# A change to a kernel

A Trainium2 kernel in raw Bass. Each change is traced through the code before it is run; then its result is given, and at the end why.

## The inputs

The reference program's inputs, by name, type and shape:

~~~text
x: float32 [64, 128, 256]
adj: int32 [64, 128, 128]
L0_gnn_attn_w: float32 [3, 512]
L0_gnn_attn_b: float32 [3]
L0_gnn_W1: float32 [3, 256, 1024]
L0_gnn_b1: float32 [3, 1024]
L0_gnn_W2: float32 [3, 1024, 256]
L0_gnn_b2: float32 [3, 256]
L0_gnn_g1: float32 [3, 256]
L0_gnn_beta1: float32 [3, 256]
L0_gnn_g2: float32 [3, 256]
L0_gnn_beta2: float32 [3, 256]
L1_gnn_W: float32 [256, 256]
L1_gnn_a: float32 [512, 1]
L2_gnn_weights: float32 [2, 256, 256]
L2_gnn_bias: float32 [16, 256]
L3_gnn_W: float32 [256, 256]
L3_gnn_b: float32 [256]
L3_gnn_attn: float32 [256, 256]
~~~

## The kernel

This version passes the check below. Parts that the changes do not touch are left out, as marked.

~~~python
import concourse.bass as bass
from concourse import mybir
from contextlib import ExitStack
F32, F16, BF16, I32 = mybir.dt.float32, mybir.dt.float16, mybir.dt.bfloat16, mybir.dt.int32
ALU, ACT, AX = mybir.AluOpType, mybir.ActivationFunctionType, mybir.AxisListType
B, N, D = 64, 128, 256
G = 4
NG = B // G
T = G * N
L = 3
KD = D // 128
H = 4 * D
KH = H // 128
STEPS = L * NG
LAST = STEPS - NG
EPS = 1e-5
SLOPE = 0.2
# ... lines 18 to 24 stand in the diff
WAR_STEP = LAST + 5
AW3_STEP = LAST + 7
# ... lines 27 to 29 left out
def networks(nc, xs, xin, adji2, x2_in, adj2_in, ident, half, bank, x, adj, attn_w, attn_b, w1, b1_down, w2, b2, g1, beta1, g2, beta2, g1_down, beta1_down, w1g, a1g, w2g, bias, w3, w3_out, b3, b3_down, attn3, out):
    ctx = ExitStack()
    with ctx:
        def sb(name, shape, dt=F32):
            return ctx.enter_context(nc.sbuf_tensor(name, shape, dt))
        def sem(name):
            return ctx.enter_context(nc.semaphore(name))
        mask = sb("mask", [128, NG, G, N], BF16)
# ... lines 38 to 43 left out
        g1b = sb("g1b", [128, L, D])
        betab = sb("betab", [128, L, D])
        g2b = sb("g2b", [128, L, D])
        beta2b = sb("beta2b", [128, L, D])
# ... lines 48 to 50 left out
        gt = sb("gt", [128, 2, KH, T], F16)
        stage = gt[:, :, :, :].rearrange("p a k t -> p (a k t)").bitcast(F32)
        ht = [sb(f"ht_{i}", [128, 2, KD, T], F16) for i in range(2)]
        z = sb("z", [128, G, D])
        z2 = sb("z2", [128, G, D])
# ... lines 56 to 63 stand in the diff
                for t in (z, z2)]
        late = xin[:, :, :, :].rearrange("p b g d -> p b (g d)")
        late_adj = adji2[:, 0, :, :]
        late_edge = adji2[:, 1, 0:2, :].rearrange("p g n -> p (g n)").bitcast(BF16).rearrange("p (g n) -> p g n", g=G)
        off_diag = adji2[:, 1, 2, 0:N // 2].bitcast(BF16)
# ... lines 69 to 74 left out
        st1 = sb("st1", [128, G, 6])
        mv1 = sb("mv1", [128, G, 2])
# ... lines 77 to 82 stand in the diff
        rstd2 = sb("rstd2", [128, G])
        st3 = sb("st3", [128, G, 6])
# ... lines 85 to 89 left out
        def region(t, parts, dt=F32):
            flat_ = t[:, 0:L - 1, :, :].rearrange("p l k h -> p (l k h)")
            return flat_ if dt == F16 else flat_.bitcast(dt)
# ... lines 93 to 96 left out
        room0, room1, room2, room3 = (region(t, F32) for t in (w1h, w1l, w2h, w2l))
# ... lines 98 to 103 left out
        b3m = room1[:, 640:768].bitcast(BF16)
        onesb = room1[:, 768:832].bitcast(BF16)
        identb = room1[:, 832:896].bitcast(BF16)
        pick = room1[:, 896:960].bitcast(BF16).rearrange("p (q m) -> p q m", q=4)
        lab = room1[:, 960:1472].bitcast(BF16).rearrange("p (b g n) -> p b g n", b=2, g=G)
        labt = room1[:, 1472:1728].bitcast(BF16)
        cnt = room1[:, 1728:1984].bitcast(BF16)
# ... lines 111 to 114 left out
        wm2 = aggt.rearrange("p k t -> p (k t)").rearrange("p (w k o) -> p w k o", w=2, k=KD)
        wo, wat, aw3 = (room3[:, 512 * i:512 * (i + 1)].rearrange("p (k o) -> p k o", k=KD) for i in range(3))
        ab2 = room3[:, 1536:2048].rearrange("p (a d) -> p a d", a=2)
        spare = aw[:, 0:L - 1, :].rearrange("p l d -> p (l d)")
        r2 = spare.rearrange("p (g d) -> p g d", g=G)
        bias0, bias1, bias2, bs0 = (spare[:, D * i:D * (i + 1)] for i in range(4))
# ... lines 121 to 127 stand in the diff
        hidden = whole(gt).bitcast(F32)
        u3t, qt = (hidden[:, 1024 * i:1024 * (i + 1)].rearrange("p (k t) -> p k t", k=KD) for i in range(2))
        hh, eb = (hidden[:, 1024 * i:1024 * (i + 1)].rearrange("p (g d) -> p g d", g=G) for i in range(2, 4))
        posb = whole(ht[0]).bitcast(F32).rearrange("p (g d) -> p g d", g=G)
        vb, ptb = (whole(ht[1]).bitcast(F32)[:, 512 * i:512 * (i + 1)].rearrange("p (g n) -> p g n", g=G)
# ... lines 133 to 160 left out
        agg = bank[5:7]
# ... lines 162 to 200 left out
        agg_ready = sem("agg_ready")
        ln1_chain = sem("ln1_chain")
# ... lines 203 to 212 stand in the diff
        gh_done = sem("gh_done")
        gelu_done = sem("gelu_done")
# ... lines 215 to 242 left out
        front_in = sem("front_in")
# ... lines 244 to 248 left out
        wa_ready, war_turned, war_done = sem("wa_ready"), sem("war_turned"), sem("war_done")
# ... lines 250 to 287 left out
        def there(s):
            return not isinstance(s, int) or 0 <= s < STEPS
# ... lines 290 to 311 left out
        def _(eng):
            def load_x(g, b):
                eng.dma_start(xs[:, g, :, :], x[g].rearrange("g n d -> n g d")).then_inc(x_in[b], 16)
# ... lines 315 to 324 left out
            eng.sem_inc(x_ready, 1)
# ... lines 326 to 335 left out
            for g in range(1, NG):
                eng.wait_ge(x_in[g % 2], 16 * (g // 2 + 1))
                eng.sem_inc(x_ready, 1)
# ... lines 339 to 350 left out
            eng.wait_ge(late_mask_done, NG - NG_FIRST)
# ... lines 352 to 359 left out
            with eng.Fori(NG, STEPS) as s:
                eng.wait_ge(x_stored, s - (NG - 1))
                eng.sem_inc(x_ready, 1)
# ... lines 363 to 371 left out
            eng.dma_start(ab2, a1g.partition_broadcast(128)).then_inc(front_in, 16)
# ... lines 373 to 393 left out
            for b in range(2):
                eng.wait_ge(out_done[b], 16 * NG // 2)
        @block.gpsimd
        def _(eng):
            eng.memset(ident[:, :], 0.0).then_inc(init_chain, 1)
            eng.memset(half[:, :], -0.5).then_inc(const_ready, 1)
            eng.wait_ge(init_chain, 1)
            eng.affine_select(out=ident[:, :], in_=ident[:, :], compare_op=ALU.not_equal, fill=1.0,
# ... lines 402 to 404 left out
            eng.tensor_scalar(off_diag[:, :], ident[:, :], 1.0, FAR, ALU.subtract, ALU.mult).then_inc(init_chain, 1)
# ... lines 406 to 409 left out
            def wide(t, l):
                return t[:, l, :].unsqueeze(1).to_broadcast([128, G, D])
# ... lines 412 to 422 stand in the diff
                eng.wait_ge(hb_chain, s + 2)
                eng.tensor_tensor(out=hb[:, own, :, :], in0=hb[:, own, :, :], in1=wide(betab, l), op=ALU.add)\
                   .then_inc(hb_ready, 1)
            def gain2(s, l):
                slot = slot_of(s)
                eng.wait_ge(z2_ready, s + 1)
                eng.tensor_tensor(out=xs[:, slot, :, :], in0=z2[:, :, :], in1=wide(g2b, l), op=ALU.mult)\
                   .then_inc(x_chain, 1)
                eng.wait_ge(x_chain, s + 1)
                eng.tensor_tensor(out=xs[:, slot, :, :], in0=xs[:, slot, :, :], in1=wide(beta2b, l), op=ALU.add)\
                   .then_inc(x_stored, 1)
            def enter(s, b):
                if there(s):
                    eng.wait_ge(x_stored, s + 1)
                    eng.wait_ge(x2_in[b], 16 * ((s - LAST) // 2 + 1) if isinstance(s, int) else ((s - LAST >> 1) + 1) * 16)
# ... lines 438 to 440 left out
            def root3(s):
                if there(s):
                    n = s - LAST
                    eng.wait_ge(var3_ready, n + 1)
                    wait(eng, u1_ready, n)
                    eng.tensor_scalar(ve3[:, :], mv3[:, :, 1], EPS, None, ALU.add).then_inc(root3_chain, 1)
                    eng.tensor_scalar(minus3[:, :], mv3[:, :, 0], -1.0, None, ALU.mult).then_inc(root3_chain, 1)
# ... lines 448 to 452 left out
            def late_low_half(p):
                high, low, _ = halves_of(p)
                eng.wait_ge(late_high, p + 1)
                eng.tensor_tensor(out=low, in0=late[:, p % 2, :], in1=high, op=ALU.subtract).then_inc(late_low, 1)
# ... lines 457 to 461 left out
            def mask_scores(s):
                if there(s):
                    eng.wait_ge(bent, s + 1)
                    if isinstance(s, int) and s < NG_FIRST:
                        eng.wait_ge(mask_chain, 2 * s + 2)
                    eng.tensor_tensor(out=v[:, :, :], in0=v[:, :, :], in1=mask[:, slot_of(s), :, :], op=ALU.add)\
                       .then_inc(masked, 1)
            def step(t, own, masks=False, piece=None, ends=False):
# ... lines 470 to 473 left out
                if piece is not None:
# ... lines 475 to 496 stand in the diff
                eng.memset(pick[:, :, :], 0.0).then_inc(pick_chain, 1)
                eng.tensor_copy(identb[:, :], ident[:, :]).then_inc(const2_ready, 1)
# ... lines 499 to 504 left out
            def outer_root(n, s, shift=False):
                if inside(s):
                    eng.wait_ge(n.var_ready, s + 1)
                    wait(eng, n.done, s)
                    eng.tensor_scalar(n.ve[:, :], n.mv[:, :, 1], EPS, None, ALU.add).then_inc(n.root_chain, 1)
                    if shift:
                        eng.tensor_scalar(n.drop[:, :], n.mv[:, :, 0], -1.0, None, ALU.mult).then_inc(n.root_chain, 1)
# ... lines 512 to 518 left out
            def mark(s, b):
                if inside(s):
                    eng.wait_ge(adj2_in[b], 16 * (s // 2 + 1))
                    wait(eng, bsc, s - 3)
                    eng.tensor_scalar(mk[:, s & 3, :, :], adji2[:, b, :, :], 0.0, -3e38, ALU.is_equal, ALU.mult)\
                       .then_inc(mk_ready, 1)
            def name_labels(s, b):
                if inside(s):
                    eng.wait_ge(adj2_in[b], 16 * (s // 2 + 1))
                    wait(eng, lab_turned, s - 1)
# ... lines 529 to 575 left out
        def _(eng):
# ... lines 577 to 588 left out
            def first_down_halves():
                eng.wait_ge(w_in[1], 16)
                eng.activation(w2h[:, 0, :, :].rearrange("p k h -> p (k h)"), stage[:, KD * H:2 * KD * H],
                               ACT.Copy, scale=WS).then_inc(w_used, 1)
            def late_high_half(p):
# ... lines 594 to 597 left out
                eng.activation(late[:, p % 2, :], late[:, p % 2, :], ACT.Copy, scale=scale).then_inc(late_scaled, 1)
                eng.wait_ge(late_scaled, p + 1)
                eng.activation(high, late[:, p % 2, :], ACT.Copy).then_inc(late_high, 1)
            def late_edges(n):
                eng.wait_ge(late_adj_in, 16 * (n + 1))
                wait(eng, late_mask_done, n)
# ... lines 604 to 622 left out
            def pt_copy(s):
                if there(s):
                    eng.wait_ge(pt_ready, s + 1)
                    eng.activation(pts[:, :, :].rearrange("p g n -> p (g n)"), sp[:, :], ACT.Copy)\
                       .then_inc(pt_copied, 1)
            def norm1(s):
                if there(s):
                    eng.wait_ge(drop1_ready, s + 1)
                    for g in range(G):
# ... lines 632 to 642 stand in the diff
                    eng.activation(gt[:, 0, m, :], hid[HID[m]][:, :], ACT.Gelu, scale=1.0 / WS,
                                   bias=b1c[:, l, m:m + 1]).then_inc(gh_done, 1)
                    eng.activation(hid[HID[m]][:, :], hid[HID[m]][:, :], ACT.Gelu, scale=1.0 / WS,
                                   bias=b1c[:, l, m:m + 1]).then_inc(gelu_done, 1)
            def norm3(s):
                if there(s):
# ... lines 649 to 651 left out
                    for g in range(G):
                        ins = eng.activation(xs[:, slot, g, :], xs[:, slot, g, :], ACT.Identity, scale=rstd3[:, g:g + 1],
                                             bias=drop3[:, g:g + 1])
                    ins.then_inc(u1_ready, 1)
            def banks_out(s, banks, ready, dst, done, bias_col=None):
                if inside(s):
                    for k in range(2):
                        eng.wait_ge(ready, 2 * s + k + 1)
                        if bias_col is None:
                            eng.activation(dst(k), banks[k][:, :], ACT.Copy).then_inc(done, 1)
# ... lines 662 to 664 left out
            def one_out(s, src, ready, dst, done):
                if inside(s):
                    eng.wait_ge(ready, s + 1)
                    eng.activation(dst, src, ACT.Copy).then_inc(done, 1)
            def outer_bend(s):
                if inside(s):
                    eng.wait_ge(fspread, s + 1)
                    eng.wait_ge(si2_ready, s + 1)
                    wait(eng, fturn, s)
# ... lines 674 to 684 left out
            def grown(s, banks, agg_ready, ri, ri_ready, e, e_ready, e_read):
                if inside(s):
                    eng.wait_ge(ri_ready, s + 1)
                    wait(eng, e_read, s)
# ... lines 689 to 692 left out
            def kept(s, banks, ri, pos, pos_ready, pos_read):
                if inside(s):
                    wait(eng, pos_read, s)
# ... lines 696 to 698 left out
            def normed(s, n, src, dst, readers):
                if inside(s):
                    eng.wait_ge(n.shift_ready, s + 1)
                    for reader, count in readers:
                        wait(eng, reader, count)
# ... lines 704 to 754 left out
            def step(t, own, edges=None, piece=None, ends=False):
                l = layer(t) if there(t) else 0
                if isinstance(t, int) and t == 0:
                    eng.wait_ge(b1_ready, 1)
                if isinstance(t, int) and t == NG:
                    eng.wait_ge(b1_ready, 1 + 2 * KD)
                fronts = isinstance(t, int) and STEPS - 2 <= t < STEPS
                for m in range(KH):
# ... lines 763 to 765 left out
                    if m == 1 and ends:
                        norm3(t - 3)
                    if m == 1 and piece is not None:
                        late_high_half(piece)
# ... lines 770 to 778 stand in the diff
                        first_front(t, m)
            def spread_weights():
                eng.wait_ge(war_turned, 1)
                eng.activation(war.rearrange("p a k f -> p (a k f)"), agg[0][:, :], ACT.Copy).then_inc(war_done, 1)
            def first_product():
                for k in range(KD):
                    eng.wait_ge(aw3_ready, k + 1)
                    eng.activation(aw3[:, k, :], agg[k][:, 0:D], ACT.Copy).then_inc(aw3_done, 1)
# ... lines 787 to 812 left out
        def _(eng):
            def spread(s):
                if there(s):
                    eng.wait_ge(cols_done, 2 * G * (s + 1))
                    wait(eng, pt_copied, s)
                    for g in range(G):
                        ins = eng.transpose(sp[:, g * N:(g + 1) * N],
                                            sij[:, G + g:G + g + 1].to_broadcast([128, 128]), ident[:, :])
                    ins.then_inc(spread_ready, 1)
            def turn(s):
                if there(s):
                    eng.wait_ge(exp_done, s + 1)
                    for g in range(G):
                        ins = eng.transpose(sp[:, g * N:(g + 1) * N], v[:, g, :], ident[:, :])
                    ins.then_inc(pt_ready, 1)
            def gather(s):
# ... lines 829 to 835 stand in the diff
            def shift():
                eng.wait_ge(cut_in, 16 * 3)
# ... lines 838 to 842 left out
                ins.then_inc(shift_ready, 1)
# ... lines 844 to 866 stand in the diff
                        for w, a in ((w1h, 0), (w1h, 1), (w1l, 0)):
                            ins = eng.matmul(hid[HID[m]][:, :], w[:, l, k, m * 128:(m + 1) * 128], ht[own][:, a, k, :],
# ... lines 869 to 871 left out
            def down(t, l, k):
                if there(t):
                    eng.wait_ge(gl_done, KH * t + k + 1)
                    for g in range(G):
                        if k == 0 and g % 2 == 0:
                            wait(eng, ff_read, 2 * (t - 1) + g // 2 + 1)
                        for a, w in ((0, w2h), (0, w2l), (1, w2h)):
                            ins = eng.matmul(pair(ff, g), gt[:, a, k, g * N:(g + 1) * N], w[:, l, k, :],
# ... lines 880 to 891 left out
            def turn_probs(s, src, src_ready, bank_, turned, bank_free, free_count):
                if inside(s):
                    eng.wait_ge(src_ready, s + 1)
                    wait(eng, bank_free, free_count)
# ... lines 896 to 907 left out
            def spread_across(s):
                if inside(s):
                    eng.wait_ge(ec_ready, 2 * G * (s + 1))
                    eng.wait_ge(mk_ready, s + 1)
                    wait(eng, labt_done, s)
# ... lines 913 to 943 left out
            def count(s):
                if inside(s):
                    if s == 0:
                        eng.wait_ge(ff_read, 2 * STEPS)
                    wait(eng, qt_done, 2 * s)
# ... lines 949 to 977 left out
            def values(s):
                if inside(s):
                    if s == 0:
                        eng.wait_ge(fpos, 1)
                    wait(eng, bpos, s)
# ... lines 983 to 989 left out
            def back_scores(s):
                if inside(s):
                    if s == 0:
                        eng.wait_ge(labt_done, 2)
                    wait(eng, bturn_done, s)
# ... lines 995 to 1010 left out
            def first_product():
                eng.wait_ge(back_in, 16 * 5)
                for o in range(KD):
                    for k in range(KD):
                        ins = eng.matmul(agg[o][:, 0:D], wat[:, k, o * 128:(o + 1) * 128], wo[:, k, :],
                                         start=(k == 0), stop=(k == KD - 1))
                    ins.then_inc(aw3_ready, 1)
            def second_product():
                for o in range(KD):
                    for k in range(KD):
                        eng.matmul(agg[o][:, 0:D], wo[:, k, o * 128:(o + 1) * 128], aw3[:, k, :],
                                   start=(k == 0), stop=(k == KD - 1))
                    for k in range(KD):
                        ins = eng.matmul(agg[o][:, D:D + 1], aw3[:, k, o * 128:(o + 1) * 128], bc[:, k:k + 1],
                                         start=(k == 0), stop=(k == KD - 1))
                ins.then_inc(mq_ready, 1)
# ... lines 1027 to 1036 stand in the diff
                    eng.wait_ge(war_done, 1)
                if t == AW3_STEP + 1:
# ... lines 1039 to 1043 left out
            def first_front(t, m):
                if t == STEPS - 2 and m == 1:
                    eng.wait_ge(const2_ready, 3)
                    eng.wait_ge(pt_copied, STEPS)
                    spread_across(0)
# ... lines 1049 to 1055 stand in the diff
                if t == STEPS - 1 and m == 5:
                    eng.wait_ge(fturn_done, 1)
                    spread_across(1)
            def step(t, own):
                l = layer(t) if there(t) else 0
                before = layer(t - 1) if there(t - 1) else 0
                if isinstance(t, int) and t == 0:
                    eng.wait_ge(w_split, KD)
                for m in range(KH):
                    up(t, l, own, m)
                    if m == 0:
                        if isinstance(t, int):
                            set_up_read(t)
                        if isinstance(t, int) and 1 <= t <= 2 * KD:
                            eng.wait_ge(b1_ready, t + 1)
                        gather(t + 1)
                    if m == 2:
# ... lines 1073 to 1080 stand in the diff
                            late_shift(t)
                        if isinstance(t, int):
                            set_up(t)
                    if isinstance(t, int) and STEPS - 2 <= t < STEPS:
                        first_front(t, m)
                    if isinstance(t, int) and t == 0 and m == BEHIND:
# ... lines 1087 to 1120 left out
        def _(eng):
            def up_low_halves():
                for k in range(KD):
                    eng.wait_ge(w_used, k + 1)
                    eng.scalar_tensor_tensor(out=w1l[:, 0, k, :], in0=stage[:, H * k:H * (k + 1)],
                                             scalar=g1c[:, 0, k:k + 1], in1=w1h[:, 0, k, :],
                                             op0=ALU.mult, op1=ALU.subtract).then_inc(w_split, 1)
            def down_low_halves():
                eng.wait_ge(w_used, KD + 1)
                eng.scalar_tensor_tensor(out=w2l[:, 0, :, :].rearrange("p k h -> p (k h)"),
                                         in0=stage[:, KD * H:2 * KD * H], scalar=WS,
                                         in1=w2h[:, 0, :, :].rearrange("p k h -> p (k h)"),
                                         op0=ALU.mult, op1=ALU.subtract).then_inc(w_split, 1)
# ... lines 1134 to 1155 left out
            def cols(s):
                if there(s):
# ... lines 1158 to 1163 stand in the diff
                            eng.scalar_tensor_tensor(out=junk[:, a, :], in0=xs[:, slot, g, :], scalar=1.0,
                                                     in1=aw[:, l, a * D:(a + 1) * D], op0=ALU.mult, op1=ALU.mult,
                                                     accum_out=sij[:, a * G + g:a * G + g + 1]).then_inc(cols_done, 1)
                    eng.wait_ge(cols_done, 2 * G * (s + 1))
                    eng.tensor_scalar(si[:, :], sij[:, 0:G],
                                      ab[:, l:l + 1] if isinstance(l, int) else ab[:, bass.ds(l, 1)], 1.0 - SLOPE,
                                      ALU.add, ALU.mult).then_inc(si_ready, 1)
            def scores(s):
                if there(s):
                    eng.wait_ge(masked, s + 1)
                    eng.scalar_tensor_tensor(out=v[:, :, :], in0=sp[:, :].rearrange("p (g n) -> p g n", g=G),
                                             scalar=SLOPE, in1=v[:, :, :], op0=ALU.mult, op1=ALU.add)\
# ... lines 1176 to 1192 left out
                eng.wait_ge(chain, base + 2 * G + 2)
                eng.tensor_scalar(ve[:, G - 1:G], mv[:, G - 1:G, 1], EPS, None, ALU.add).then_inc(var_ready, 1)
# ... lines 1195 to 1201 stand in the diff
                        eng.scalar_tensor_tensor(out=z[:, g, :], in0=pair(agg, g), scalar=rinv[:, g:g + 1],
                                                 in1=xs[:, slot_of(s), g, :], op0=ALU.mult, op1=ALU.add)\
# ... lines 1204 to 1221 stand in the diff
                    eng.tensor_tensor(out=gt[:, 1, m, :], in0=hid[HID[m]][:, :], in1=gt[:, 0, m, :], op=ALU.subtract)\
                       .then_inc(gl_done, 1)
            def residual2(t, own):
                if there(t):
                    eng.wait_ge(hb_ready, t + 1)
                    wait(eng, x_chain, t)
                    for i in range(2):
                        eng.wait_ge(ff_ready, 2 * t + i + 1)
                        eng.scalar_tensor_tensor(out=z2[:, 2 * i:2 * i + 2, :].rearrange("p g d -> p (g d)"),
                                                 in0=ff[i][:, :], scalar=1.0 / WS,
                                                 in1=hb[:, own, 2 * i:2 * i + 2, :].rearrange("p g d -> p (g d)"),
                                                 op0=ALU.mult, op1=ALU.add).then_inc(ff_read, 1)
# ... lines 1234 to 1249 left out
            def moments3(s):
                if there(s):
# ... lines 1252 to 1255 left out
                    wait(eng, drop3_ready, n)
                    for g in range(G):
                        if g:
                            eng.wait_ge(ln3_chain, base + g)
                        eng.bn_stats(st3[:, g, :], xs[:, slot, g, :]).then_inc(ln3_chain, 1)
# ... lines 1261 to 1265 left out
            def norm2_end(t):
                if there(t):
                    eng.wait_ge(rstd2_ready, t + 1)
                    for g in range(G):
                        ins = eng.tensor_scalar(z2[:, g, :], z2[:, g, :], mv2[:, g, 0:1], rstd2[:, g:g + 1],
                                                ALU.subtract, ALU.mult)
                    ins.then_inc(z2_ready, 1)
            def outer_moments(s, n, src, ready, per=1, shared=False):
                if inside(s):
                    base = (G + 1) * s
                    for g in range(G):
# ... lines 1277 to 1281 left out
                        if g == 0:
                            wait(eng, n.shift_ready if shared else n.rstd_ready, s)
# ... lines 1284 to 1291 left out
            def normed(s, n, src, dst, readers=()):
                if inside(s):
                    eng.wait_ge(n.rstd_ready, s + 1)
                    for reader, count in readers:
                        wait(eng, reader, count)
                    for g in range(G):
                        ins = eng.tensor_scalar(dst[:, g, :], src(g), n.mv[:, g, 0:1], n.rstd[:, g:g + 1],
                                                ALU.subtract, ALU.mult)
                    ins.then_inc(n.done, 1)
            def hots(s, part):
                if inside(s):
                    eng.wait_ge(labt_done, s + 1)
                    wait(eng, cnt_ready, s)
                    for l in range(4 * part, 4 * part + 4):
                        ins = eng.tensor_scalar(hot[:, l, :], labt[:, :], float(l), None, ALU.is_equal)
                    ins.then_inc(hot_ready, 1)
            def outer_cols(s, graphs=range(G)):
                if inside(s):
                    wait(eng, fbent, s)
                    wait(eng, fspread, s)
                    for g in graphs:
                        for a in range(2):
                            wait(eng, ec_ready, 2 * G * s + 2 * g + a - 1)
                            eng.scalar_tensor_tensor(out=junk[:, a, :], in0=xs[:, s, g, :], scalar=1.0,
                                                     in1=war[:, a, :, :].rearrange("p k f -> p (k f)"),
                                                     op0=ALU.mult, op1=ALU.mult,
                                                     accum_out=ec[:, a * G + g:a * G + g + 1]).then_inc(ec_ready, 1)
                    if G - 1 not in graphs:
                        return
                    eng.wait_ge(ec_ready, 2 * G * (s + 1))
                    eng.tensor_scalar(si2[:, :], ec[:, 0:G], 1.0 - SLOPE, None, ALU.mult).then_inc(si2_ready, 1)
            def front_scores(s):
                if inside(s):
                    eng.wait_ge(fbent, s + 1)
                    eng.scalar_tensor_tensor(out=vf[:, :, :], in0=fs(s)[:, :].rearrange("p (g n) -> p g n", g=G),
                                             scalar=SLOPE, in1=vf[:, :, :], op0=ALU.mult, op1=ALU.add)\
# ... lines 1328 to 1352 left out
            def capped(s, e, e_ready, base, dst, sum_ready, readers=()):
                if inside(s):
                    eng.wait_ge(e_ready, s + 1)
                    for reader, count in readers:
                        wait(eng, reader, count)
# ... lines 1358 to 1385 left out
            def dots():
                eng.wait_ge(front_in, 32)
                for k in range(KD):
                    for a in range(2):
                        c = KD * k + a
                        wait(eng, wa_ready, c - 1)
# ... lines 1392 to 1394 left out
            def parts(src, rest1, rest2, first, second, dst, rows, n):
                eng.tensor_scalar(first, src, 1.0, None, ALU.mult).then_inc(made, 1)
                eng.wait_ge(made, n + 1)
                eng.tensor_tensor(out=rest1, in0=src, in1=first, op=ALU.subtract).then_inc(made, 1)
                eng.wait_ge(made, n + 2)
                eng.tensor_scalar(second, rest1, 1.0, None, ALU.mult).then_inc(made, 1)
                eng.tensor_scalar(dst, first, rows[0], None, ALU.mult).then_inc(made, 1)
                eng.wait_ge(made, n + 4)
                eng.tensor_tensor(out=rest2, in0=rest1, in1=second, op=ALU.subtract).then_inc(made, 1)
# ... lines 1404 to 1408 left out
            def middle():
                eng.tensor_tensor(out=flat(wm), in0=wm2[:, 0, :, :].rearrange("p k o -> p (k o)"),
                                  in1=wm2[:, 1, :, :].rearrange("p k o -> p (k o)"), op=ALU.add).then_inc(made, 1)
                eng.tensor_reduce(row[:, :], ident[:, :].rearrange("p (c a q) -> p a c q", c=4, q=4), AX.XY, ALU.add)\
                   .then_inc(made, 1)
                eng.wait_ge(made, 2)
                for k in range(KD):
                    ins = eng.scalar_tensor_tensor(out=wm[:, k, k * 128:(k + 1) * 128], in0=ident[:, :], scalar=2.0,
                                                   in1=wm[:, k, k * 128:(k + 1) * 128], op0=ALU.mult, op1=ALU.add)
                ins.then_inc(made, 1)
            def queries_out():
                eng.wait_ge(mq_ready, 1)
                for o in range(KD):
                    eng.tensor_scalar(mq[:, o, :], agg[o][:, 0:D], 1.0, None, ALU.mult)
                    ins = eng.tensor_scalar(cq[:, o:o + 1], agg[o][:, D:D + 1], 1.0, None, ALU.mult)
                ins.then_inc(mq_done, 1)
            def set_up(t):
                if t == WAR_STEP - 1:
                    dots()
                    eng.wait_ge(wa_ready, 2 * KD)
                if t == WAR_STEP + 2:
                    eng.wait_ge(mid_in, 16 * 13)
                    middle()
                if t == WAR_STEP + 3:
                    parts(bias0, bias1, bias2, part0, part1, biasm, [row[:, a:a + 1] for a in range(3)], 3)
                if t == WAR_STEP + 4:
                    eng.wait_ge(back_in, 16 * 5)
                    parts(bs0, bs1, bs2, bpart0, bpart1, b3m, [ident[:, a:a + 1] for a in range(3)], 10)
                if t == MQ_STEP + 1:
                    queries_out()
            def step(t, own, ends=False):
                fronts = isinstance(t, int) and t >= STEPS - 3
                if not isinstance(t, int) or t > 0:
                    gelu_low(t - 1, KH - 1)
                if fronts and t == STEPS - 1:
                    outer_cols(1)
                if isinstance(t, int) and 1 <= t <= 2 * KD:
                    shift(t, piece_place(t - 1)[0], agg[0])
                if isinstance(t, int) and t == 1:
                    eng.wait_ge(more_cols_in, 16)
                if not isinstance(t, int) or t >= 0:
# ... lines 1450 to 1452 left out
                gelu_low(t, 0)
# ... lines 1454 to 1464 stand in the diff
                if fronts and t == STEPS - 2:
                    front_scores(0)
# ... lines 1467 to 1475 stand in the diff
                if fronts:
# ... lines 1477 to 1486 stand in the diff
                    hots(0, 1)
# ... lines 1488 to 1492 left out
                if fronts and t == STEPS - 2:
                    largest(0)
            def first_cols(t, q):
                if t == STEPS - 3:
                    outer_cols(0, [q])
                if t == STEPS - 2 and q == 0:
                    hots(0, 2)
                if t == STEPS - 1 and q == 0:
                    hots(0, 3)
                if t == STEPS - 1 and q == 1:
                    capped(0, ef, fexpd, xs[:, 0, :, :], r2, fsum)
# ... lines 1504 to 1513 left out
            eng.tensor_scalar(g1c[:, :, :], g1c[:, :, :], WS, None, ALU.mult).then_inc(g1c_ready, 1)
# ... lines 1515 to 1534 left out
def wait(eng, sem, value):
    if not isinstance(value, int) or value > 0:
        eng.wait_ge(sem, value)
def layer(s):
    return s // NG if isinstance(s, int) else (s >> (NG.bit_length() - 1)).with_bounds(min_val=0, max_val=L - 1)
# ... lines 1540 to 1542 left out
def build(nc, x, adj, first, others, out):
    with (
        nc.sbuf_tensor("xs", [128, NG, G, D], F32) as xs,
        nc.sbuf_tensor("xin", [128, 2, G, D], F32) as xin,
        nc.sbuf_tensor("adji", [128, 2, G, N], I32) as adji,
        nc.sbuf_tensor("ident", [128, 128], F32) as ident,
        nc.sbuf_tensor("half", [128, G], F32) as half,
        ExitStack() as ctx,
    ):
        bank = [ctx.enter_context(nc.psum_tensor(f"bank{i}", [128, T], F32)) for i in range(8)]
# ... lines 1553 to 1586 left out
~~~

## The check

Each version is built for the chip and then run in the instruction-level simulator with its race detector on. The run must end, and the outputs must be finite and agree with the reference within bounds. A version can fail by a data race, a semaphore race, a deadlock, NaN or inf, wrong values, a read of memory that it has not written, or a refusal by the build. The simulator fills memory that was never written with NaN and refuses most reads of bytes that still belong to an earlier tile.

## Change 1, to the kernel above

~~~diff
--- before.py
+++ after.py
@@ -18,7 +18,7 @@
 FAR = 9e15
 WS = 64.0
 HB = 3
-HID = (0, 1, 0, 2, 1, 0, 2, 1)
+HID = (0, 1, 2, 0, 1, 2, 0, 1)
 BEHIND = 3
 NG_FIRST = 4
 PIECES = 4 * (L - 1)
@@ -56,8 +56,10 @@
         hb = sb("hb", [128, 2, G, D])
         v = sb("v", [128, G, N])
         pts = sb("pts", [128, G, N])
-        junk = sb("junk", [128, 2, D])
-        edge = sb("edge", [128, G, N])
+        zh = sb("zh", [128, 2, KD, G, 128], F16)
+        junk = zh[:, 0, :, :, :].rearrange("p k g n -> p (k g n)").bitcast(F32).rearrange("p (a d) -> p a d", a=2)
+        edge = mask[:, NG - 2:NG, :, :].rearrange("p s g n -> p (s g n)").bitcast(F32)\
+            .rearrange("p (g n) -> p g n", g=G)
         junk_b2 = ht[1][:, :, :, :].rearrange("p a k t -> p (a k t)").bitcast(F32)[:, 0:L * D]\
             .rearrange("p (l d) -> p l d", l=L)
         adji = [t[:, :, :].rearrange("p g d -> p (g d)").rearrange("p (b g n) -> p b g n", b=2, g=G).bitcast(I32)
@@ -77,6 +79,7 @@
         ve1 = sb("ve1", [128, G])
         rstd1 = sb("rstd1", [128, G])
         drop1 = sb("drop1", [128, G])
+        minus1 = sb("minus1", [128, G])
         st2 = sb("st2", [128, G, 6])
         mv2 = sb("mv2", [128, G, 2])
         ve2 = sb("ve2", [128, G])
@@ -121,7 +124,7 @@
         vf, left, ptf, last = (t[:, 0:L - 1, :].rearrange("p l d -> p (l d)") for t in (g1b, betab, g2b, beta2b))
         vf, left, ptf = (t.rearrange("p (g n) -> p g n", g=G) for t in (vf, left, ptf))
         bs1, bs2 = last[:, 0:D], last[:, D:2 * D]
-        part0, part1, bpart0, bpart1 = (edge[:, i, :].bitcast(BF16) for i in range(4))
+        part0, part1, bpart0, bpart1 = (room1[:, 1472 + 128 * i:1600 + 128 * i].bitcast(BF16) for i in range(4))
         hot = mask[:, :, :, :].rearrange("p s g n -> p s (g n)")
         u2t = z[:, :, :].rearrange("p g d -> p (g d)").rearrange("p (k t) -> p k t", k=KD)
         u3 = [hb[:, i, :, :] for i in range(2)]
@@ -203,10 +206,12 @@
         var1_ready = sem("var1_ready")
         rstd1_ready = sem("rstd1_ready")
         drop1_ready = sem("drop1_ready")
+        minus1_ready = sem("minus1_ready")
         z_ready = sem("z_ready")
-        ht_ready = sem("ht_ready")
+        zl_ready = sem("zl_ready")
+        ht_in = sem("ht_in")
+        ht_go = sem("ht_go")
         hth_done = sem("hth_done")
-        htl_done = sem("htl_done")
         hb_chain = sem("hb_chain")
         hb_ready = sem("hb_ready")
         hid_ready = sem("hid_ready")
@@ -412,11 +417,17 @@
             def root(var_ready, rstd_ready, ve, rstd, s):
                 eng.wait_ge(var_ready, s + 1)
                 eng.tensor_tensor(out=rstd[:, :], in0=ve[:, :], in1=half[:, :], op=ALU.pow).then_inc(rstd_ready, 1)
+            def drop(s):
+                eng.tensor_scalar(minus1[:, :], mv1[:, :, 0], -1.0, None, ALU.mult).then_inc(minus1_ready, 1)
+                eng.wait_ge(minus1_ready, s + 1)
+                eng.wait_ge(rstd1_ready, s + 1)
+                eng.tensor_tensor(out=drop1[:, :], in0=minus1[:, :], in1=rstd1[:, :], op=ALU.mult)\
+                   .then_inc(drop1_ready, 1)
             def gain1(s, l, own):
                 if isinstance(s, int) and s == 0:
                     gains()
                     eng.wait_ge(hb_chain, 1)
-                eng.wait_ge(z_ready, s + 1)
+                eng.wait_ge(zl_ready, s + 1)
                 wait(eng, ff_read, 2 * (s - 1))
                 eng.tensor_tensor(out=hb[:, own, :, :], in0=z[:, :, :], in1=wide(g1b, l), op=ALU.mult)\
                    .then_inc(hb_chain, 1)
@@ -475,22 +486,18 @@
                     late_low_half(piece)
                 if there(t + 1):
                     root(var1_ready, rstd1_ready, ve1, rstd1, t + 1)
+                    drop(t + 1)
                 mask_scores(t + 2)
                 if ends:
                     enter(t - 2, own)
                 if there(t - 1):
                     root(var2_ready, rstd2_ready, ve2, rstd2, t - 1)
+                if there(t - 1):
+                    gain2(t - 1, layer(t - 1))
+                if there(t + 1):
+                    gain1(t + 1, layer(t + 1), 1 - own)
                 if ends:
-                    if there(t - 1):
-                        gain2(t - 1, layer(t - 1))
-                    if there(t + 1):
-                        gain1(t + 1, layer(t + 1), 1 - own)
                     root3(t - 2)
-                else:
-                    if there(t + 1):
-                        gain1(t + 1, layer(t + 1), 1 - own)
-                    if there(t - 1):
-                        gain2(t - 1, layer(t - 1))
             def constants():
                 eng.wait_ge(ff_ready, 2 * LAST)
                 eng.memset(bias0, 0.0).then_inc(zero_ready, 1)
@@ -632,11 +639,18 @@
                         ins = eng.activation(z[:, g, :], z[:, g, :], ACT.Identity, scale=rstd1[:, g:g + 1],
                                              bias=drop1[:, g:g + 1])
                     ins.then_inc(z_ready, 1)
-            def heads(s, own):
-                if there(s):
-                    for k in range(KD):
-                        eng.wait_ge(ht_ready, KD * s + k + 1)
-                        eng.activation(ht[own][:, 0, k, :], agg[k][:, :], ACT.Copy).then_inc(hth_done, 1)
+            def heads(s):
+                if there(s):
+                    eng.wait_ge(z_ready, s + 1)
+                    eng.activation(zh[:, 0, :, :, :].rearrange("p k g n -> p g k n"),
+                                   z[:, :, :].rearrange("p g (k n) -> p g k n", k=KD), ACT.Copy).then_inc(hth_done, 1)
+            def turn_heads(s, own):
+                if there(s):
+                    eng.wait_ge(zl_ready, s + 1)
+                    eng.sem_inc(ht_go, 1)
+                    eng.dma_start_transpose(ht[own][:, :, :, :].rearrange("p a k (g n) -> p (a k g) n", n=N),
+                                            zh[:, :, :, :, :].rearrange("p a k g n -> p (a k g n)"))\
+                       .then_inc(ht_in, 16)
             def gelu(t, l, m):
                 if there(t):
                     eng.wait_ge(hid_ready, KH * t + m + 1)
@@ -770,9 +784,10 @@
                     if m == 2:
                         bend(t + 2)
                         norm1(t + 1)
+                        heads(t + 1)
                     if m == 4:
-                        heads(t + 1, 1 - own)
                         exps(t + 2)
+                        turn_heads(t + 1, 1 - own)
                     if m == 6:
                         pt_copy(t + 2)
                     if fronts:
@@ -829,7 +844,7 @@
                 if there(s):
                     eng.wait_ge(pt_copied, s + 1)
                     eng.wait_ge(x_ready, s + 1)
-                    wait(eng, htl_done, KD * s)
+                    wait(eng, ln1_chain, (2 * G + 2) * (s - 1) + G)
                     for g in range(G):
                         eng.matmul(pair(agg, g), pts[:, g, :], xs[:, slot_of(s), g, :], start=True, stop=True)\
                            .then_inc(agg_ready, 1)
@@ -844,23 +859,15 @@
             def late_shift(p):
                 l, _, k = piece_place(p)
                 eng.wait_ge(late_in[p % 2], 16 * (p // 2 + 1))
-                eng.wait_ge(htl_done, KD * (p + 2))
+                eng.wait_ge(ln1_chain, (2 * G + 2) * (p + 1) + G)
                 for m in range(KH):
                     ins = eng.matmul(agg[0][:, m:m + 1], late[:, k, 128 * m:128 * (m + 1)], beta1c[:, l, k:k + 1],
                                      start=True, stop=True)
                 ins.then_inc(shift_ready, 1)
-            def heads(s):
-                if there(s):
-                    eng.wait_ge(z_ready, s + 1)
-                    for k in range(KD):
-                        for g in range(G):
-                            ins = eng.transpose(agg[k][:, g * N:(g + 1) * N], z[:, g, k * 128:(k + 1) * 128],
-                                                ident[:, :])
-                        ins.then_inc(ht_ready, 1)
             def up(t, l, own, m):
                 if there(t):
                     if m == 0:
-                        eng.wait_ge(htl_done, KD * (t + 1))
+                        eng.wait_ge(ht_in, 16 * (t + 1))
                     wait(eng, gl_done, KH * t + reuse(m))
                     n = 0
                     for k in range(KD):
@@ -1027,10 +1034,10 @@
             def set_up(t):
                 if t == LABEL_STEP:
                     eng.wait_ge(const2_ready, 3)
-                    eng.wait_ge(htl_done, KD * (t + 2))
+                    eng.wait_ge(ln1_chain, (2 * G + 2) * (t + 1) + G)
                     turn_labels(0, 0)
                 if t in (WAR_STEP, AW3_STEP, MQ_STEP):
-                    eng.wait_ge(htl_done, KD * (t + 2))
+                    eng.wait_ge(ln1_chain, (2 * G + 2) * (t + 1) + G)
                     (spread_weights if t == WAR_STEP else first_product if t == AW3_STEP else second_product)()
             def set_up_read(t):
                 if t == WAR_STEP + 1:
@@ -1049,7 +1056,7 @@
                 if t == STEPS - 1 and m == 1:
                     turn_probs(0, vf, ftop, fs(0), fturn, fchain, 1)
                 if t == STEPS - 1 and m == 2:
-                    eng.wait_ge(htl_done, KD * STEPS)
+                    eng.wait_ge(ln1_chain, (2 * G + 2) * (STEPS - 1) + G)
                     gather_across(0)
                 if t == STEPS - 1 and m == 4:
                     project(0)
@@ -1073,8 +1080,6 @@
                         spread(t + 2)
                     if isinstance(t, int) and t == -1 and m == 2:
                         shift()
-                    if m == 4:
-                        heads(t + 1)
                     if m == KH - 1:
                         turn(t + 2)
                         if isinstance(t, int) and 0 <= t < 2 * KD:
@@ -1158,6 +1163,7 @@
                     l, slot = layer(s), slot_of(s)
                     eng.wait_ge(x_ready, s + 1)
                     wait(eng, bent, s)
+                    wait(eng, ht_in, 16 * (s - 1))
                     for g in range(G):
                         for a in range(2):
                             wait(eng, cols_done, 2 * G * s + 2 * g + a - 1)
@@ -1195,7 +1201,6 @@
             def gathered(s):
                 if there(s):
                     wait(eng, hb_ready, s)
-                    wait(eng, ht_ready, KD * s)
                     eng.wait_ge(rinv_ready, s + 1)
                     for g in range(G):
                         eng.wait_ge(agg_ready, G * s + g // 2 * 2 + 2)
@@ -1204,18 +1209,15 @@
                            .then_inc(ln1_chain, 1)
             def moments1(s):
                 if there(s):
+                    wait(eng, drop1_ready, s)
                     moments(z, st1, mv1, ve1, ln1_chain, (2 * G + 2) * s, var1_ready)
-            def drop(s):
-                if there(s):
-                    eng.wait_ge(rstd1_ready, s + 1)
-                    eng.scalar_tensor_tensor(out=drop1[:, :], in0=mv1[:, :, 0], scalar=-1.0, in1=rstd1[:, :],
-                                             op0=ALU.mult, op1=ALU.mult).then_inc(drop1_ready, 1)
-            def head_low(s, own):
-                if there(s):
-                    for k in range(KD):
-                        eng.wait_ge(hth_done, KD * s + k + 1)
-                        eng.tensor_tensor(out=ht[own][:, 1, k, :], in0=agg[k][:, :], in1=ht[own][:, 0, k, :],
-                                          op=ALU.subtract).then_inc(htl_done, 1)
+            def head_low(s):
+                if there(s):
+                    eng.wait_ge(hth_done, s + 1)
+                    eng.tensor_tensor(out=zh[:, 1, :, :, :].rearrange("p k g n -> p g k n"),
+                                      in0=z[:, :, :].rearrange("p g (k n) -> p g k n", k=KD),
+                                      in1=zh[:, 0, :, :, :].rearrange("p k g n -> p g k n"),
+                                      op=ALU.subtract).then_inc(zl_ready, 1)
             def gelu_low(t, m):
                 if there(t):
                     eng.wait_ge(gelu_done, KH * t + m + 1)
@@ -1454,11 +1456,10 @@
                 moments1(t + 1)
                 gelu_low(t, 1)
                 residual2(t - 1, 1 - own)
-                drop(t + 1)
                 if isinstance(t, int) and t == -1:
                     down_low_halves()
                     shift(0, 0, ff[0])
-                    head_low(0, 0)
+                    head_low(0)
                 gelu_low(t, 2)
                 moments2(t - 1)
                 scores(t + 2)
@@ -1467,9 +1468,10 @@
                 if isinstance(t, int) and t == -1:
                     for g in range(2, NG_FIRST):
                         first_mask(g)
-                if ends:
-                    norm2_end(t - 1)
                 gelu_low(t, 3)
+                if not isinstance(t, int) or t >= 0:
+                    head_low(t + 1)
+                norm2_end(t - 1)
                 if fronts:
                     first_cols(t, 0)
                 gelu_low(t, 4)
@@ -1477,10 +1479,6 @@
                     first_cols(t, 1)
                 if ends:
                     moments3(t - 2)
-                else:
-                    norm2_end(t - 1)
-                if not isinstance(t, int) or t >= 0:
-                    head_low(t + 1, 1 - own)
                 gelu_low(t, 5)
                 if isinstance(t, int) and t == STEPS - 4:
                     hots(0, 0)
~~~

### Trace

1. The diff, hunk by hunk.
- `HID` becomes (0,1,2,0,1,2,0,1), the hid bank per m.
- `junk` moves onto `zh[:,0]`, `edge` onto mask slots 14 and 15; `zh` is new, [128,2,2,4,128] F16.
- `minus1` is new.
- `part0..bpart1` move to room1 columns 1472 to 1984.
- Semaphores: `minus1_ready`, `zl_ready`, `ht_in`, `ht_go` arrive; `ht_ready`, `htl_done` go.
- GpSimd gets `drop`; `gain1` waits `zl_ready`; `gain2` now precedes `gain1` always.
- ScalarE `heads` casts z into `zh[:,0]`; `turn_heads` issues a DMA transpose of `zh` into `ht[own]`.
- `gather`, `late_shift`, `set_up`, `first_front` wait on `ln1_chain`; `up` waits on `ht_in`; the PE head transposes go.
- `cols` waits `ht_in`; `gathered` loses a wait; `moments1` waits `drop1_ready`; `head_low` writes `zh[:,1]`.
- The VectorE step is reordered.

2. Sizes. `zh[:,0]` is 2·4·128 = 1024 F16 = 2048 bytes per partition = 512 F32, which is [2,256] for `junk`. Mask slots 14 and 15 hold 2·4·128 BF16 = 2048 bytes, [4,128] F32 for `edge`. Each `part` is 128 F32 columns, 256 BF16, as before. Shapes fit.

3. Is the DMA transpose legal and right? It is on the ScalarE queue, 2-byte dtype, 128 partitions, SBUF destination; the Trainium skill's DMA page requires HWDGE, 2-byte and partitions a multiple of 16. Input column (a k g)·128+c becomes partition c of block (a k g), which is `ht[c,a,k,(g n)]`. The layout matches what `up` reads. One issuing engine gives one transposing stream in the printed lines.

4. HID reuse. Banks 0,1,2 cycle; `wait(eng, gl_done, KH * t + reuse(m))` uses a helper that is left out. If it is computed from `HID`, the last user is m-3 within a step. The deciding lines are left out.

5. `ht[1-own]` at step t: its last readers are the `up(t-1)` matmuls. ScalarE has run gelu(t,0) to gelu(t,4) before issuing, and each waits `hid_ready`, past every matmul of t-1. The transpose cannot overwrite them early. `up(t)` at m=0 waits `ht_in` 16(t+1), the full count for transposes 0..t.

6. z reuse. `gathered(s)` waits `hb_ready` s; `gain1(s-1)` waited `zl_ready` s; `head_low(s-1)` waited `hth_done` s. All readers of z are in that chain, so the removed `ht_ready` wait is covered. The agg banks are now read only by `gathered`, and `ln1_chain` (2G+2)(s-1)+G = 10(s-1)+4 marks its four reads of step s-1. For s=1 this is 4.

7. `drop`: `minus1` is written, then `minus1_ready` and `rstd1_ready` are waited, then the product. mv1 is rewritten by `moments1(s)` only after `drop1_ready` s. drop1 is rewritten only after a var1 that depends on z_ready of the previous step through `hb_ready`.

8. Order for deadlock. Step t on VectorE: moments1(t+1), scores, gelu_low(3), head_low(t+1), norm2_end(t-1). ScalarE at m=2: bend, norm1, heads. GpSimd: root, drop, mask_scores, root2, gain2, gain1. `head_low` needs heads, heads needs drop, drop needs moments1; `norm2_end` needs root2, which comes before gain2. No cycle among printed lines.

9. `zh` rewritten by `heads(s)` while transpose s-1 reads? `cols(s+1)` waits `ht_in` 16·s, all transposes through s-1. The call of `cols` is left out, but the count fits cols(t+3) late in step t. For s=47 no cols(48) exists; there `up(46)` waits `ht_in` 752 and gelu(46,0) precedes heads(47) on ScalarE. Closed there.

10. `junk` writers in `cols`: cols(3) waits `ht_in` 32, transposes 0 and 1; cols(20) waits 304, transposes 0..18; cols(47) waits 736, transposes 0..45. After it, `eng.wait_ge(cols_done, 2 * G * (s + 1))` completes the writes before later moments release the next heads. This writer is guarded.

11. `junk` has another writer: `outer_cols`, `out=junk[:, a, :]`. Is it held behind the transpose? STEPS = 3·16 = 48. At t = 45, `fronts` is true and VectorE runs head_low(46), norm2_end(44), then `first_cols(t, 0)`, which calls `outer_cols(0, [0])`. Its waits: fbent 0 and fspread 0, both skipped by `wait`; ec_ready at -1 and 0, both skipped. Neither names `ht_in`. So both halves of `zh[:,0]`, 2048 bytes, are written just after norm2_end(44).

12. The reader in that step: ScalarE at m=4 of t=45 runs `turn_heads(46)`, waits `zl_ready` 47, given by head_low(46), and issues the DMA that reads all of `zh`. There(46) holds. The DMA starts only after head_low(46), and the junk writes follow head_low(46) on VectorE. Between them stands norm2_end(44), whose `rstd2_ready` 45 comes from GpSimd root2(44) behind var2 and mask_scores(47); neither depends on `ht_in` 16·47. The DMA skill page puts about 2 µs on a DMA and makes only its completion semaphore an ordering. The write and the DMA read have no edge either way.

13. q=1 follows after gelu_low(45,4), again with no `ht_in`. At t=47 `outer_cols(1)` runs right after gelu_low(46,7), whose wait is on gelu_done, not on transpose 47. That is a second unguarded place.

14. `part0..` overlap `labt` (1472:1728) and `cnt` (1728:1984). They are used at steps 40 and 41; `hots(0,0)` reads labt at 44. LABEL_STEP is left out, so this stays open. `edge` on mask slots 14 and 15 has its users left out too.

15. Weighing. The slot, z, ht and PSUM orderings close. The aliasing of `junk` with `zh[:,0]` is guarded in `cols` but not in `outer_cols` at t=45, where VectorE overwrites the high half of z for step 46 while the transpose is yet to read it or is reading it. No schedule supplies the missing edge, so the race detector should report it; wrong values would be the consequence. Forecast: a data race.

Verdict before the run: it fails with a data race (chance of passing: 5 in 100).

### Result

The version failed with a data race.

~~~text
RaceCondition: Single-core race (core 0)
WRITE(zh) without proper synchronization with prior op READ(zh) that updates ht_in to 592, but this WRITE only waited on ht_in >= 576. The prior op is SDMA packets on HWDGE queue of Activation (qActDynamicHW) engines 0,1,2,3,4,5,6,7,8,9,10,11,12,13,14,15 (#42 on engine 0).
Prior Instruction I-2735 : ACT DmaTransposeAnt out=[dt.float16@ht_0_set:[[2048, 128], [128, 16], [1, 128]]] in=[dt.float16@zh_set:[[2048, 128], [1, 2048]]] tile_src_rows=16 tile_src_cols=128  update:S[ht_in]+=16
Current Instruction I-12855 : DVE TensorScalarPtr wait:S[front_in]>=32 out=[dt.float32@zh_set:[[1024, 128], [1, 256]], dt.float32@wa_set:[[4, 128], [1, 1]]] in=[dt.float32@w1h_set:[[3072, 128], [1, 256]], 1, dt.float32@w2l_set+1536:[[3072, 128], [1, 256]]] op0=AluOpType.mult reverse0=False op1=AluOpType.mult reverse1=False apply_transpose=False is_tensor_scalar_addr=False is_scalar_tensor_tensor=True is_tensor_tensor_scan=False negate_second_output=False  update:S[wa_ready]++1
~~~

## Trying a fix

The message's writer is not the one step 11 names. It waits for `front_in` 32 and updates `wa_ready`, so it belongs to `dots()`. Its left-out instruction writes `zh` at offset 0, which is `junk[:, 0, :]`. `set_up(t)` calls `dots()` at `WAR_STEP - 1` = 32 + 5 - 1 = 36. During step 35 ScalarE issues `turn_heads(36)`, the 37th transpose, bringing `ht_in` to 16 * 37 = 592. VectorE has waited only for 576, the count in `cols(37)`. Moving `junk` onto `zh[:, 0]` set this off. A repair can wait for 592 before the first product. Steps 11 and 13 find the same slip around `outer_cols`: graph 0 at t=45 needs 16 * 47 = 752, and `outer_cols(1)` at t=47 needs 16 * 48 = 768. Waits keep the new space-saving alias.

~~~diff
--- before.py
+++ after.py
@@ -1387,4 +1387,5 @@
                 normed(i + 1, n2, lambda g: r2[:, g, :], r2)
             def dots():
+                eng.wait_ge(ht_in, 16 * WAR_STEP)
                 eng.wait_ge(front_in, 32)
                 for k in range(KD):
@@ -1444,4 +1445,5 @@
                     gelu_low(t - 1, KH - 1)
                 if fronts and t == STEPS - 1:
+                    eng.wait_ge(ht_in, 16 * STEPS)
                     outer_cols(1)
                 if isinstance(t, int) and 1 <= t <= 2 * KD:
@@ -1493,4 +1495,5 @@
             def first_cols(t, q):
                 if t == STEPS - 3:
+                    eng.wait_ge(ht_in, 16 * (STEPS - 1))
                     outer_cols(0, [q])
                 if t == STEPS - 2 and q == 0:
~~~

The three waits put every printed scratch use behind the completed transpose. Each counted transpose needs a `head_low` that VectorE has already run, and the next one needs a later `head_low`, so neither a cycle through `head_low` nor an uncounted early increment appears. `dots()` likely stands before `moments1(37)`, which keeps `heads(37)` behind its writes. The remaining risk lies in left-out users of `edge`, `labt`, `cnt` and `junk`, whose races the first report could hide. A pass is somewhat more likely than not. Chance of passing: 68 in 100.

The patched version passed the check.

The run shows that with the three waits the simulator reports no race; the patched version was not run on a chip. The patch cures the fault: the writes of `dots()` and `outer_cols` now follow the transpose whose source they would overwrite. The two `outer_cols` waits were not tested alone, so the run does not prove them needed. VectorE gives up overlapping these products with the transpose. The place of `dots()` before `moments1(37)` rested on left-out lines.

## Why change 1 failed

The rule that decides the case is that an engine's write to bytes that an earlier DMA reads must be ordered after that DMA has completed, here by the engine's own wait or by a chain of waits for its full completion count. Of this, the Trainium skill's DMA page states that the completion semaphore is the ordering that a kernel author has, and that only its full count means the data has landed. Before the change `junk = sb("junk", [128, 2, D])` was its own tensor, which no printed DMA reads, and that kept the scratch writes apart from DMA reads. A chip could be harmed too: an early write would put products into the transposed high half. How often it would arrive early is not run.

The trace in hindsight. The forecast was right, and steps 11 to 13 found the cause, `junk` over `zh` without an `ht_in` wait, but at later sites than the one reported. Step 15's "guarded in `cols` but not in `outer_cols`" is incomplete: it leaves out `dots()`, whose write is on left-out lines. Step 9's "late in step t" for cols(t+3) was a guess. It would put `cols(38)`, with its wait for 592, in step 35 before `dots()`, and the message shows only 576. Step 6's "read only by `gathered`" is false: `shift(t, piece_place(t - 1)[0], agg[0])`, `spread_weights`, `first_product` and `queries_out` also read agg banks, and `ln1_chain` does not count those reads. The change keeps separate waits for some of them, such as `b1_ready` and `war_done`, and the message names no fault there. The `outer_cols` sites at t = 45 and 47 are likely races that the message does not name; the patched version puts a wait on `ht_in` before each. The pass also settles step 4's open bank reuse and step 14's open aliases, for the simulator only.

To carry over. When a scratch tensor becomes a view of a buffer that a DMA reads, list every writer of the scratch name, one-off setup helpers included, and check that each is ordered after the completion of every DMA before it that reads those bytes, for instance by its own wait or by a chain of waits for the full completion count.
